# A change to a kernel

A Trainium2 kernel in raw Bass. Each change is traced through the code before it is run; then its result is given, and at the end why.

## The inputs

From the reference program:

~~~python
kernel_name = 'mk_cond_seq_d2_seqx_r2_cb07d2'
~~~

The reference program's inputs, by name, type and shape:

~~~text
x: float32 [32, 128, 512]
cond_2048: float32 [32, 1024]
mask_BxS_ik0: int32 [32, 128]
mask_BxSx1_fk1: float32 [32, 128, 1]
L0_cond_norm_scale: float32 [512]
L0_cond_norm_bias: float32 [512]
L0_cond_Wq: float32 [512, 512]
L0_cond_bq: float32 [512]
L0_cond_Wk: float32 [512, 512]
L0_cond_bk: float32 [512]
L0_cond_Wv: float32 [512, 512]
L0_cond_bv: float32 [512]
L0_cond_film_emb_W: float32 [1024, 1024]
L0_cond_film_emb_b: float32 [1024]
L0_cond_film_norm_scale: float32 [512]
L0_cond_film_norm_bias: float32 [512]
L0_cond_film_out_W: float32 [512, 512]
L0_cond_film_out_b: float32 [512]
L1_cond_ln_w: float32 [512]
L1_cond_ln_b: float32 [512]
L1_cond_Wq: float32 [512, 512]
L1_cond_bq: float32 [512]
L1_cond_Wk: float32 [512, 512]
L1_cond_bk: float32 [512]
L1_cond_Wv: float32 [512, 512]
L1_cond_bv: float32 [512]
L1_cond_W_emb: float32 [1024, 1024]
L1_cond_b_emb: float32 [1024]
L1_cond_ln2_w: float32 [512]
L1_cond_ln2_b: float32 [512]
L1_cond_W_out: float32 [512, 512]
L1_cond_b_out: float32 [512]
~~~

## The kernel

This version passes the check below. Parts that the changes do not touch are left out, as marked.

~~~python
from contextlib import ExitStack
import concourse.bass as bass
from concourse import mybir
F32 = mybir.dt.float32
F32R = mybir.dt.float32r
I32 = mybir.dt.int32
ALU = mybir.AluOpType
ACT = mybir.ActivationFunctionType
AX = mybir.AxisListType
P = 128
VECTORS = ["norm_scale", "norm_bias", "bk", "film_scale", "film_bias", "film_b"]
MATS = ["k", "v", "q", "o"]
EPS = 1e-5
BIG = 2.0 ** 127
HUGE = 3.0e38
def build_blocks(nc, x, cond, mask0, mask1, weights, film_w, vec_rows, bias_rows, out):
    B, T, D = x.shape
    E = cond.shape[1]
    C = D // P
    EC = E // P
    NT = 2 * B
    PAIR = 2 * T
    Q = P // 32
    HEAD = [D // 16, D // 8]
    NSTEP = NT
    VROWS = vec_rows.shape[0] // 2
    assert T == P and C == 4 and E == 2 * D
    row_of, at = {}, 0
    for name in VECTORS:
        row_of[name] = at
        at += (2 * D if name == "film_b" else D) // P
    assert at == VROWS
    ctx = ExitStack()
    with ctx:
        def sb(name, shape, dt=F32):
            return ctx.enter_context(nc.sbuf_tensor(name, shape, dt))
        def sem(name):
            return ctx.enter_context(nc.semaphore(name))
        X = sb("X", [P, B, D])
        WH = [sb(f"WH_{m}", [P, C, D], F32R) for m in MATS]
        WL = [sb(f"WL_{m}", [P, C, D], F32R) for m in MATS]
        STAGE = sb("STAGE", [P, C, D])
        XN = sb("XN", [P, 2, 2 * P])
        XF = sb("XF", [P, 2, PAIR])
        XH = [sb(f"XH{n}", [P, C, PAIR], F32R) for n in range(2)]
        XL = [sb(f"XL{n}", [P, C, PAIR], F32R) for n in range(2)]
        SK = [sb(f"SK{n}", [P, C, PAIR]) for n in range(2)]
        SQ = [sb(f"SQ{n}", [P, D]) for n in range(2)]
        VV = sb("VV", [P, 3, D + 16])
        EK = sb("EK", [P, D])
        EQ = sb("EQ", [P, D])
        ATT = sb("ATT", [P, 2, 2 * (P + Q)])
        YN = sb("YN", [P, D])
        Z = sb("Z", [P, D])
        H = sb("H", [P, D])
        HH = sb("HH", [P, D], F32R)
        HL = sb("HL", [P, D], F32R)
        BB = sb("BB", [P, 3, D])
        MB = [sb(f"MB{n}", [P, PAIR]) for n in range(2)]
        ident = sb("ident", [P, P])
        VALID = [sb(f"VALID{l}", [P, B]) for l in range(2)]
        CT = sb("CT", [P, EC, B])
        G = sb("G", [P, C, B])
        U = sb("U", [P, C, B])
        FA = [sb(f"FA{l}", [P, C, B]) for l in range(2)]
        FC = [sb(f"FC{l}", [P, C, B]) for l in range(2)]
        VC = sb("VC", [P, 2 * VROWS])
        CP = sb("CP", [P, D])
        FOLD = sb("FOLD", [P, B])
        half = sb("half", [P, 1])
        RING = 8
        BNX, BNY = sb("BNX", [P, 6]), sb("BNY", [P, 6])
        MVX = sb("MVX", [P, RING, 2])
        RSX = sb("RSX", [P, RING])
        VEX = sb("VEX", [P, 1])
        MVY = sb("MVY", [P, 2])
        RSY = sb("RSY", [P, 1])
        VEY = sb("VEY", [P, 1])
        KM = sb("KM", [P, 2, 2])
        KB = sb("KB", [P, 2, 2])
        QM = sb("QM", [P, D // min(HEAD)])
        AB = sb("AB", [P, C, 32])
        RK = sb("RK", [P, C, 1])
        RQ = sb("RQ", [P, 16])
        ones = EK[:, 0:P]
        VR = H[0:2 * VROWS, 0:P]
        COND = SK[1][0:B, :, :].rearrange("b c n -> b (c n)")
        CTH = [Z[0:B, :], EQ[0:B, :]]
        MI = SQ[1][0:B, 0:T].bitcast(I32)
        MF = SQ[1][0:B, T:2 * T]
        MT = SQ[1][0:B, 2 * T:3 * T]
        STAGES = [STAGE, X[:, 8:12, :], X[:, 12:16, :]] + [STAGE] * 5
        FQ = 2 * D // 4
        FILM0 = X[:, 16:32, :].rearrange("p (k h) n -> p k (h n)", h=2)
        FILM1 = STAGE[:, :, :].rearrange("p c (h n) -> p (c h) n", h=2)
        PS = ctx.enter_context(nc.psum_tensor("PS", [P, 8, 512], F32))
        B_K, B_VO, B_Q, B_XK, B_TQ, B_TY, B_ATT = 0, 1, 2, 3, 4, 5, 6
        XLOADS = [(0, 1), (1, 1), (2, 2), (4, 4), (8, 4), (12, 4), (16, 8), (24, 8)]
        ld_x = [sem(f"ld_x{n}") for n in range(len(XLOADS))]
        ld_w = [sem(f"ld_w{n}") for n in range(4)]
        ld_wc = [[sem(f"ld_w{n}_{c}") for c in range(C)] for n in range(4, 8)]
        low_w = [[sem(f"low_w{n}_{c}") for c in range(C)] for n in range(8)]
        ld_film = [sem(f"ld_film{n}") for n in range(6)]
        ld_vec, ld_mask, ld_cond = sem("ld_vec"), sem("ld_mask"), sem("ld_cond")
        ld_bias = [sem(f"ld_bias{n}") for n in range(6)]
        ld_mb = [sem(f"ld_mb{n}") for n in range(2)]
        st_out = sem("st_out")
        pool_const, pool_x, pool_y = sem("pool_const"), sem("pool_x"), sem("pool_y")
        pool_own, pool_bo = sem("pool_own"), sem("pool_bo")
        pool_mb, pool_q = sem("pool_mb"), sem("pool_q")
        pe_vec, pe_cond, pe_valid, pe_count = sem("pe_vec"), sem("pe_cond"), sem("pe_valid"), sem("pe_count")
        pe_k, pe_v, pe_q, pe_o = sem("pe_k"), sem("pe_v"), sem("pe_q"), sem("pe_o")
        pe_tk, pe_tq, pe_ty, pe_a = sem("pe_tk"), sem("pe_tq"), sem("pe_ty"), sem("pe_a")
        pe_att, pe_y, pe_film = sem("pe_att"), sem("pe_y"), sem("pe_film")
        pe_fold, act_cp = sem("pe_fold"), sem("act_cp")
        act_cond, act_w = sem("act_cond"), sem("act_w")
        act_ek, act_eq, act_z, act_t = sem("act_ek"), sem("act_eq"), sem("act_z"), sem("act_t")
        act_v, act_hh, act_xf, act_xh = sem("act_v"), sem("act_hh"), sem("act_xf"), sem("act_xh")
        dve_v, dve_q = sem("dve_v"), sem("dve_q")
        dve_vec, dve_cond, dve_mask = sem("dve_vec"), sem("dve_cond"), sem("dve_mask")
        dve_ks, dve_qm, dve_stat = sem("dve_ks"), sem("dve_qm"), sem("dve_stat")
        dve_xn, dve_xl, dve_x = sem("dve_xn"), sem("dve_xl"), sem("dve_x")
        dve_att, dve_yr, dve_ystat, dve_yn = sem("dve_att"), sem("dve_yr"), sem("dve_ystat"), sem("dve_yn")
        dve_mask_rows, dve_valid = sem("dve_mask_rows"), sem("dve_valid")
        dve_h, dve_hl, dve_film, dve_own = sem("dve_h"), sem("dve_hl"), sem("dve_film"), sem("dve_own")
        def vec(l, name, c0=0, n=C):
            r = l * VROWS + row_of[name] + c0
            return VC[:, r:r + n]
        def x_load_of(tile):
            return next(n for n, (a, k) in enumerate(XLOADS) if a <= tile < a + k)
        FILM_STEPS = [(0, 0, D), (0, D, D)] + [(1, n * FQ, FQ) for n in range(4)]
        FILM_SLOTS = [1, 2, 6, 9, 12, 15]
        def stats_at(s):
            return [s + 4] if s + 4 < NT else []
        LOW_ON_DVE = [range(C), range(C), [3], [], range(2), range(2, C), range(C), []]
        SPLIT_MID, SPLIT_LATE, SPLIT_END = {31: [4], 32: [6]}, {31: [5]}, {1: [3], 34: [7]}
        LAST_USE = {4: pe_k, 5: pe_v, 6: pe_q, 7: pe_o}
        SLOTS = range(NT)
        t0, t1, t2 = NT - 3, NT - 2, NT - 1
        DRAIN = [("turn", t1), ("attention", t1), ("heads", t1), ("turn_y", t0), ("turn", t2), ("film", t0),
                 ("mix", t1), ("y", t1), ("attention", t2), ("heads", t2), ("h", t0), ("norm_y", t1), ("mix", t2),
                 ("turn_y", t1), ("film", t1), ("h_low", t0), ("output", t0), ("y", t2), ("h", t1), ("norm_y", t2),
                 ("turn_y", t2), ("film", t2), ("h_low", t1), ("output", t1), ("add_x", t0), ("h", t2),
                 ("add_x", t1), ("h_low", t2), ("output", t2), ("add_x", t2)]
        def bank_out(o):
            return {t1: B_K, t2: B_Q}.get(o, B_VO)
        def with_ones(l, i):
            n = HEAD[l] * (D + 16) // D
            return VV[:, i % 3, :].rearrange("p (h n) -> p h n", n=n)[:, :, 0:1 + HEAD[l]]
        def wait_weights(eng, w, c):
            if w >= 4:
                eng.wait_ge(ld_wc[w - 4][c], 16)
            elif c == 0:
                eng.wait_ge(ld_w[w], 16)
        def low_on_pool(w):
            return [c for c in range(C) if c not in LOW_ON_DVE[w]]
        def split_low(eng, w, chunks):
            for c in chunks:
                wait_weights(eng, w, c)
                eng.wait_ge(act_w, C * w + c + 1)
                eng.tensor_tensor(WL[w % 4][:, c, :], STAGES[w][:, c, :], WH[w % 4][:, c, :].bitcast(F32),
                                  ALU.subtract).then_inc(low_w[w][c], 1)
        def load_mask(eng, g):
            l, r = divmod(g, B // 2)
            src = (mask0, mask1)[l].rearrange("(g t) n -> g (t n)", t=2)[r:r + 1]
            dst = MB[g % 2][:, :].bitcast(I32) if l == 0 else MB[g % 2][:, :]
            eng.dma_start(dst, src.partition_broadcast(P)).then_inc(ld_mb[g % 2], 16)
        block = ctx.enter_context(nc.Block())
        @block.sync
        def _(eng):
            def load_x(n):
                a, k = XLOADS[n]
                eng.dma_start(X[:, a:a + k, :], x[a:a + k].rearrange("b t d -> t b d")).then_inc(ld_x[n], 16)
            def load_w(w):
                src = weights[w // 4][w % 4].rearrange("(c p) n -> p c n", p=P)
                if w < 4:
                    eng.dma_start(STAGES[w][:, :, :], src).then_inc(ld_w[w], 16)
                else:
                    for c in range(C):
                        if w > 4:
                            eng.wait_ge(low_w[w - 1][c], 1)
                        eng.dma_start(STAGE[:, c, :], src[:, c, :]).then_inc(ld_wc[w - 4][c], 16)
            def load_film(n):
                l, a, k = FILM_STEPS[n]
                dst = FILM0[:, :, a:a + k] if l == 0 else FILM1
                eng.dma_start(dst, film_w[l].rearrange("(k p) n -> p k n", p=P)[:, :, a:a + k]).then_inc(ld_film[n], 16)
            def wait_split(w):
                for c in range(C):
                    eng.wait_ge(low_w[w][c], 1)
            def load_second_bias(r, used):
                eng.wait_ge(used, B)
                eng.dma_start(BB[:, r, :], bias_rows[3 + r:4 + r].partition_broadcast(P)).then_inc(ld_bias[3 + r], 16)
            def store(b):
                eng.wait_ge(dve_x, B + b + 1)
                eng.dma_start(out[b], X[:, b, :]).then_inc(st_out, 16)
            load_x(0)
            load_x(1)
            load_w(0)
            load_w(1)
            load_w(2)
            load_x(2)
            for r in range(3):
# ... lines 203 to 207 left out
            load_w(3)
            wait_split(1)
            load_x(4)
            wait_split(2)
            load_x(5)
            for s in range(1, NT):
                if s % 2 == 0 and s + 2 < NT:
                    eng.wait_ge(dve_ks, s)
                    load_mask(eng, s // 2 + 1)
                if s == 3:
                    eng.wait_ge(pe_film, 2)
                    load_x(6)
                    load_x(7)
                    wait_split(3)
                for n in range(2, 6):
                    if s == FILM_SLOTS[n - 1] + 1:
                        eng.wait_ge(pe_film, n)
                        load_film(n)
                if s == FILM_SLOTS[-1] + 1:
# ... lines 227 to 241 left out
        def _(eng):
            eng.memset(ident[:, :], 0.0).then_inc(pool_own, 1)
            eng.wait_ge(pool_own, 1)
            eng.affine_select(out=ident[:, :], in_=ident[:, :], compare_op=ALU.not_equal, fill=1.0,
                              base=0, pattern=[[-1, P]], channel_multiplier=1).then_inc(pool_const, 1)
# ... lines 247 to 251 left out
            eng.wait_ge(pool_const, 2)
            own = [1]
            def root(var, plus, out_):
                eng.tensor_scalar(plus, var, EPS, None, ALU.add).then_inc(pool_own, 1)
                own[0] += 1
                eng.wait_ge(pool_own, own[0])
                return eng.tensor_tensor(out_, plus, half[:, :], ALU.pow)
            def root_x(n):
                eng.wait_ge(dve_stat, n + 1)
                root(MVX[:, n % RING, 1:2], VEX[:, :], RSX[:, n % RING:n % RING + 1]).then_inc(pool_x, 1)
                eng.wait_ge(pool_x, n + 1)
            def root_y(j):
                eng.wait_ge(dve_ystat, j + 1)
                root(MVY[:, 1:2], VEY[:, :], RSY[:, :]).then_inc(pool_y, 1)
                eng.wait_ge(pool_y, j + 1)
            def add_bo(i):
                l, b = divmod(i, B)
                eng.wait_ge(dve_xn, 2 * (i // 2) + 2)
                if b == 0:
                    eng.wait_ge(ld_bias[3 * l + 2], 16)
                eng.tensor_tensor(X[:, b, :], X[:, b, :], BB[:, 2, :], ALU.add).then_inc(pool_bo, 1)
            def queries(i):
                w = HEAD[i // B]
                eng.wait_ge(dve_qm, i + 1)
                sq = SQ[i % 2][:, :].rearrange("p (h n) -> p h n", n=w)
                eng.tensor_tensor(sq, sq, QM[:, 0:D // w].unsqueeze(2).to_broadcast([P, D // w, w]), ALU.subtract)\
                   .then_inc(pool_q, 1)
            def mask_of_keys(g):
                eng.wait_ge(ld_mb[g % 2], 16 * (g // 2 + 1))
                mb = MB[g % 2][:, :]
                if g < B // 2:
                    ins = eng.tensor_scalar(mb, mb.bitcast(I32), 1.0, -BIG, ALU.is_equal, ALU.mult)
                else:
                    ins = eng.tensor_scalar(mb, mb, 1.0, 1.0e6, ALU.subtract, ALU.mult)
                ins.then_inc(pool_mb, 1)
            root_x(0)
            root_x(1)
# ... lines 289 to 292 left out
            for s in SLOTS:
                for n in stats_at(s):
                    root_x(n)
                if 0 <= s < NT:
# ... lines 297 to 309 left out
        def _(eng):
# ... lines 311 to 316 left out
            def split_high(w, chunks=range(C)):
                if w in LAST_USE:
                    eng.wait_ge(LAST_USE[w], B)
                for c in chunks:
                    wait_weights(eng, w, c)
                    eng.activation(WH[w % 4][:, c, :], STAGES[w][:, c, :], ACT.Copy).then_inc(act_w, 1)
            def exp_k(j):
                eng.wait_ge(pe_tk, j + 1)
                eng.wait_ge(pe_att, j)
                eng.activation(EK[:, :], PS[:, B_XK, :], ACT.Exp).then_inc(act_ek, 1)
            def exp_q(j):
                eng.wait_ge(pe_tq, j + 1)
                eng.wait_ge(pe_y, j)
                eng.activation(EQ[:, :], PS[:, B_TQ, :], ACT.Exp).then_inc(act_eq, 1)
            def film(o):
                l, b = divmod(o, B)
                eng.wait_ge(pe_ty, o + 1)
                eng.wait_ge(dve_film, 2 if l == 0 else 6)
                eng.wait_ge(dve_h, o)
                for c in range(C):
                    z = eng.activation(Z[:, c * P:c * P + P], PS[:, B_TY, c * P:c * P + P], ACT.Identity,
                                       bias=FC[l][:, c, b:b + 1], scale=FA[l][:, c, b:b + 1])
                z.then_inc(act_z, 1)
                eng.wait_ge(act_z, o + 1)
                eng.wait_ge(dve_hl, o)
                eng.activation(H[:, :], Z[:, :], ACT.Tanh).then_inc(act_t, 1)
            def values(i):
                l, b = divmod(i, B)
                eng.wait_ge(dve_v, i + 1)
                eng.wait_ge(dve_mask, 1)
                v = with_ones(l, i)[:, :, 1:]
                eng.activation(v, v, ACT.Copy, scale=VALID[l][:, b:b + 1]).then_inc(act_v, 1)
            def conditioning_sums(n):
                k = FILM_STEPS[n][2]
                eng.wait_ge(pe_film, n + 1)
                eng.wait_ge(pe_fold, n)
                eng.activation(CP[:, 0:k], PS[:, B_Q, 0:k], ACT.Copy).then_inc(act_cp, 1)
            def h_high(o):
                eng.wait_ge(dve_h, o + 1)
                eng.wait_ge(pe_o, o)
                eng.activation(HH[:, :], H[:, :], ACT.Copy).then_inc(act_hh, 1)
            def x_turned(m):
                g, p = divmod(m, 2)
                l = g // (B // 2)
                eng.wait_ge(pe_a, m + 1)
                if m == 0:
                    eng.wait_ge(dve_vec, 1)
                eng.wait_ge(dve_xl, m)
                eng.wait_ge(act_xh, m)
                for cc in range(2):
                    f = eng.activation(XF[:, cc, :], PS[:, B_XK, cc * PAIR:(cc + 1) * PAIR], ACT.Identity,
                                       bias=vec(l, "norm_bias", 2 * p + cc, 1),
                                       scale=vec(l, "norm_scale", 2 * p + cc, 1))
                f.then_inc(act_xf, 1)
                eng.wait_ge(act_xf, m + 1)
                if g >= 2:
                    eng.wait_ge(pe_q, 2 * g - 2)
                eng.activation(XH[g % 2][:, 2 * p:2 * p + 2, :], XF[:, :, :], ACT.Copy).then_inc(act_xh, 1)
            x_turned(0)
            split_high(0, range(2))
            x_turned(1)
            split_high(0, range(2, C))
            split_high(1)
            eng.wait_ge(ld_cond, 16)
            for n in range(2):
                eng.activation(CTH[n], COND[:, n * D:n * D + D], ACT.Tanh, scale=0.5).then_inc(act_cond, 1)
            split_high(2)
            for s in SLOTS:
# ... lines 385 to 391 left out
                    film(o)
                for w in SPLIT_MID.get(s, []):
                    split_high(w)
                if 0 < i < NT:
                    values(i)
                if 0 <= o < NT:
                    h_high(o)
                if m < NSTEP:
                    x_turned(m)
                if s == 0:
                    values(0)
                for w in SPLIT_LATE.get(s, []) + SPLIT_END.get(s, []):
                    split_high(w)
            for stage, n in DRAIN:
                if stage == "turn":
                    exp_k(n)
                    exp_q(n)
                elif stage == "film":
                    film(n)
                elif stage == "h":
                    h_high(n)
        @block.tensor
        def _(eng):
            def bank(b, a=0, n=512):
                return PS[:, b, a:a + n]
            def split_product(dst, left, right, fresh=None):
                for c in range(C):
                    if fresh is not None:
                        eng.wait_ge(low_w[fresh][c], 1)
                    for a, b in ((0, 0), (0, 1), (1, 0)):
                        mm = eng.matmul(dst, left[a](c), right[b](c), start=(c == 0 and a + b == 0),
                                        stop=(c == C - 1 and a == 1))
                return mm
            def keys(i):
                g, p = divmod(i, 2)
                l = i // B
                eng.wait_ge(act_xh, 2 * g + 2)
                eng.wait_ge(dve_xl, 2 * g + 2)
                eng.wait_ge(dve_ks, i)
                xs = [lambda c: XH[g % 2][:, c, :], lambda c: XL[g % 2][:, c, :]]
                for cc in range(2):
                    f = (2 * p + cc) * P
                    ws = [lambda c: WH[0][:, c, f:f + P], lambda c: WL[0][:, c, f:f + P]]
                    dst = bank(B_K, cc * PAIR, PAIR)
                    mm = split_product(dst, ws, xs, fresh=(4 * l if i % B == 0 and cc == 0 else None))
                mm.then_inc(pe_k, 1)
            def project_x(i, mat, dst, done):
                l, g, t = i // B, i // 2, i % 2
                xs = [lambda c: XH[g % 2][:, c, t * T:t * T + T], lambda c: XL[g % 2][:, c, t * T:t * T + T]]
                ws = [lambda c: WH[mat][:, c, :], lambda c: WL[mat][:, c, :]]
                split_product(dst, xs, ws, fresh=(4 * l + mat if i % B == 0 else None)).then_inc(done, 1)
            def values(i):
                eng.wait_ge(dve_v, i)
                if i >= 4:
                    eng.wait_ge(dve_x, i - 3)
                project_x(i, 1, bank(B_VO), pe_v)
            def queries(i):
                eng.wait_ge(dve_q, i)
                eng.wait_ge(act_cp, sum(s <= i for s in FILM_SLOTS))
                project_x(i, 2, bank(B_Q), pe_q)
            def turn_keys(j):
                g, t = divmod(j, 2)
                eng.wait_ge(dve_ks, 2 * g + 2)
                eng.wait_ge(act_xf, min(j + 4, NSTEP))
                for c in range(C):
                    mm = eng.transpose(bank(B_XK, c * P, P), SK[g % 2][:, c, t * T:t * T + T], ident[:, :])
                mm.then_inc(pe_tk, 1)
            def turn_queries(j):
                eng.wait_ge(pool_q, j + 1)
                eng.wait_ge(act_eq, j)
                for c in range(C):
                    mm = eng.transpose(bank(B_TQ, c * P, P), SQ[j % 2][:, c * P:c * P + P], ident[:, :])
                mm.then_inc(pe_tq, 1)
            def turn_y(o):
                eng.wait_ge(dve_yn, o + 1)
                eng.wait_ge(act_z, o)
                eng.wait_ge(dve_film, sum(s < o + 3 for s in FILM_SLOTS))
                for c in range(C):
                    mm = eng.transpose(bank(B_TY, c * P, P), YN[:, c * P:c * P + P], ident[:, :])
                mm.then_inc(pe_ty, 1)
            def attention(j):
                w = HEAD[j // B]
                eng.wait_ge(act_ek, j + 1)
                eng.wait_ge(act_v, j + 1)
                eng.wait_ge(dve_yr, j)
                v = with_ones(j // B, j)
                for c in range(C):
                    for f in range(0, P, w):
                        mm = eng.matmul(PS[f:f + w, B_ATT, c * (w + 1):(c + 1) * (w + 1)],
                                        EK[:, c * P + f:c * P + f + w], v[:, (c * P + f) // w, :],
                                        start=True, stop=True, tile_position=(0, f))
                mm.then_inc(pe_att, 1)
            def mix(j):
                eng.wait_ge(act_eq, j + 1)
                eng.wait_ge(dve_att, j + 1)
                W = P + Q
                for c in range(C):
                    mm = eng.matmul(bank(B_ATT + c // 2, (c % 2) * W, W), EQ[:, c * P:c * P + P],
                                    ATT[:, c // 2, (c % 2) * W:(c % 2 + 1) * W], start=True, stop=True)
                mm.then_inc(pe_y, 1)
            def output(o):
                l = o // B
                eng.wait_ge(act_hh, o + 1)
                eng.wait_ge(dve_hl, o + 1)
                eng.wait_ge(dve_v, min(o + 4, NT))
                if o == NT - 3:
                    eng.wait_ge(dve_x, o)
                hs = [lambda c: HH[:, c * P:c * P + P], lambda c: HL[:, c * P:c * P + P]]
                ws = [lambda c: WH[3][:, c, :], lambda c: WL[3][:, c, :]]
                split_product(bank(bank_out(o)), hs, ws, fresh=(4 * l + 3 if o % B == 0 else None)).then_inc(pe_o, 1)
            def turn_x(m):
                eng.wait_ge(dve_xn, m + 1)
                eng.wait_ge(act_xf, m)
                if m >= 4:
                    eng.wait_ge(act_ek, m - 3)
                for cc in range(2):
                    for t in range(2):
                        mm = eng.transpose(bank(B_XK, cc * PAIR + t * T, T), XN[:, t, cc * P:cc * P + P], ident[:, :])
                mm.then_inc(pe_a, 1)
            def conditioning(n):
                l, a, k = FILM_STEPS[n]
                eng.wait_ge(ld_film[n], 16)
                eng.wait_ge(dve_cond, 2)
                eng.wait_ge(dve_q, FILM_SLOTS[n])
                w = FILM0[:, :, a:a + k] if l == 0 else FILM1
                for c in range(EC):
                    g = c % 4
                    mm = eng.matmul(PS[g * B:(g + 1) * B, B_Q, 0:k], CT[:, c, :], w[:, c, :],
                                    start=(c < 4), stop=(c >= EC - 4), tile_position=(0, g * B))
                mm.then_inc(pe_film, 1)
            def conditioning_fold(n):
                eng.wait_ge(act_cp, n + 1)
                eng.wait_ge(act_z, max(FILM_SLOTS[n] - 2, 0))
                for c in range(FILM_STEPS[n][2] // P):
                    mm = eng.matmul(bank(B_TY, c * B, B), CP[:, c * P:c * P + P], FOLD[:, :], start=True, stop=True)
                mm.then_inc(pe_fold, 1)
# ... lines 528 to 533 left out
            for s in SLOTS:
# ... lines 535 to 539 left out
                if 0 <= j < NT:
                    turn_keys(j)
                    turn_queries(j)
                if 0 <= o < NT:
                    turn_y(o)
                if 0 <= i < NT:
                    values(i)
                if 0 <= j < NT:
                    attention(j)
                if 1 <= s and m < NSTEP:
                    turn_x(m)
                if s == 0:
                    eng.wait_ge(dve_mask_rows, 1)
                    for l in range(2):
                        mm = eng.transpose(bank(B_TY, (EC + l) * B, B), MT if l == 0 else MF, ident[0:B, 0:B])
                    mm.then_inc(pe_valid, 1)
                if s in FILM_SLOTS:
                    conditioning_fold(FILM_SLOTS.index(s))
                if 0 <= i < NT:
# ... lines 559 to 585 left out
        def _(eng):
            own = [0]
            def then(ins):
                own[0] += 1
                ins.then_inc(dve_own, 1)
                eng.wait_ge(dve_own, own[0])
            def stat_x(n):
                if n < B:
                    if n in [a for a, _ in XLOADS]:
                        eng.wait_ge(ld_x[x_load_of(n)], 16)
                else:
                    eng.wait_ge(dve_x, n - B + 1)
                then(eng.bn_stats(BNX[:, :], X[:, n % B, :]))
                if n >= RING:
                    eng.wait_ge(pool_x, n - RING + 1)
                eng.bn_aggr(MVX[:, n % RING, :], BNX[:, :]).then_inc(dve_stat, 1)
                eng.wait_ge(dve_stat, n + 1)
            def norm_x(m):
                g, p = divmod(m, 2)
                eng.wait_ge(pool_x, 2 * g + 2)
                eng.wait_ge(pe_a, m)
                for t in range(2):
                    n = 2 * g + t
                    r = n % RING
                    ins = eng.tensor_scalar(XN[:, t, :], X[:, n % B, 2 * p * P:2 * (p + 1) * P], MVX[:, r, 0:1],
                                            RSX[:, r:r + 1], ALU.subtract, ALU.mult)
                ins.then_inc(dve_xn, 1)
            def x_low(m):
                g, p = divmod(m, 2)
                eng.wait_ge(act_xh, m + 1)
                if g >= 2:
                    eng.wait_ge(pe_q, 2 * g - 2)
                dst = slice(2 * p, 2 * p + 2)
                eng.tensor_tensor(XL[g % 2][:, dst, :], XF[:, :, :], XH[g % 2][:, dst, :].bitcast(F32),
                                  ALU.subtract).then_inc(dve_xl, 1)
            def keys(i):
                l, g, p = i // B, i // 2, i % 2
                eng.wait_ge(pe_k, i + 1)
                eng.wait_ge(pool_mb, g + 1)
                if g >= 2:
                    eng.wait_ge(pe_tk, 2 * g - 2)
                sk = SK[g % 2][:, 2 * p:2 * p + 2, :]
                then(eng.tensor_tensor(sk, PS[:, B_K, :].rearrange("p (c n) -> p c n", c=2),
                                       MB[g % 2][:, :].unsqueeze(1).to_broadcast([P, 2, PAIR]), ALU.add))
                then(eng.tensor_reduce(KM[:, :, :].rearrange("p c t -> p (c t)"),
                                       sk.rearrange("p c (t n) -> p (c t) n", t=2), AX.X, ALU.max))
                bk = vec(l, "bk", 2 * p, 2)
                then(eng.tensor_tensor(KB[:, :, :], KM[:, :, :], bk.unsqueeze(2).to_broadcast([P, 2, 2]), ALU.add))
                for cc in range(2):
                    half_sk = sk[:, cc, :].rearrange("p (t n) -> p t n", t=2)
                    ins = eng.scalar_tensor_tensor(
                        out=half_sk, in0=half_sk, scalar=bk[:, cc:cc + 1],
                        in1=KB[:, cc, :].unsqueeze(2).to_broadcast([P, 2, T]), op0=ALU.add, op1=ALU.subtract)
                ins.then_inc(dve_ks, 1)
            def queries(i):
                w = HEAD[i // B]
                eng.wait_ge(pe_q, i + 1)
                if i % B == 0:
                    eng.wait_ge(ld_bias[3 * (i // B) + 1], 16)
                if i >= 2:
                    eng.wait_ge(pe_tq, i - 1)
                eng.tensor_tensor(SQ[i % 2][:, :], PS[:, B_Q, :], BB[:, 1, :], ALU.add).then_inc(dve_q, 1)
                eng.wait_ge(dve_q, i + 1)
                sq = SQ[i % 2][:, :].rearrange("p (h n) -> p h n", n=w)
                eng.wait_ge(pool_q, i)
                eng.tensor_reduce(QM[:, 0:D // w], sq, AX.X, ALU.max).then_inc(dve_qm, 1)
            def values(i):
                eng.wait_ge(pe_v, i + 1)
                if i % B == 0:
                    eng.wait_ge(ld_bias[3 * (i // B)], 16)
                if i >= 3:
                    eng.wait_ge(pe_att, i - 2)
                w = HEAD[i // B]
                eng.tensor_tensor(with_ones(i // B, i)[:, :, 1:], PS[:, B_VO, :].rearrange("p (h n) -> p h n", n=w),
                                  BB[:, 0, :].rearrange("p (h n) -> p h n", n=w), ALU.add).then_inc(dve_v, 1)
            def heads(j):
# ... lines 662 to 675 left out
                for a in range(0, P, w):
# ... lines 677 to 679 left out
                    else:
                        ins = eng.tensor_tensor(own_block,
                                                ps[a:a + w, :, 1:].rearrange("p (b c) n -> p b c n", b=2),
                                                RK[a:a + w, :, :].rearrange("p (b c) n -> p b c n", b=2)
                                                .to_broadcast([w, 2, 2, w]), ALU.mult)
                ins.then_inc(dve_att, 1)
            def mixed(j):
                eng.wait_ge(pe_y, j + 1)
# ... lines 688 to 691 left out
                eng.tensor_tensor(YN[:, :].rearrange("p (b h n) -> p b h n", b=2, n=32),
                                  PS[:, B_ATT:B_ATT + 2, Q:Q + 2 * P].rearrange("p b (h n) -> p b h n", n=32),
                                  RQ[:, :].rearrange("p (b h) -> p b h", b=2).unsqueeze(3).to_broadcast([P, 2, 8, 32]),
                                  ALU.mult).then_inc(dve_yr, 1)
                eng.wait_ge(dve_yr, j + 1)
                then(eng.bn_stats(BNY[:, :], YN[:, :]))
                eng.wait_ge(pool_y, j)
                eng.bn_aggr(MVY[:, :], BNY[:, :]).then_inc(dve_ystat, 1)
            def norm_y(j):
                eng.wait_ge(dve_ystat, j + 1)
                eng.wait_ge(pool_y, j + 1)
                eng.tensor_scalar(YN[:, :], YN[:, :], MVY[:, 0:1], RSY[:, :], ALU.subtract, ALU.mult)\
                   .then_inc(dve_yn, 1)
            def h_mul(o):
                eng.wait_ge(act_t, o + 1)
                eng.scalar_tensor_tensor(out=H[:, :], in0=H[:, :], scalar=1.0, in1=Z[:, :],
                                         op0=ALU.add, op1=ALU.mult).then_inc(dve_h, 1)
            def h_low(o):
                eng.wait_ge(act_hh, o + 1)
                eng.wait_ge(dve_h, o + 1)
                eng.wait_ge(pe_o, o)
                eng.tensor_tensor(HL[:, :], H[:, :], HH[:, :].bitcast(F32), ALU.subtract).then_inc(dve_hl, 1)
            def add_x(o):
                eng.wait_ge(pe_o, o + 1)
                b = o % B
                eng.wait_ge(pool_bo, o + 1)
                eng.tensor_tensor(X[:, b, :], PS[:, bank_out(o), :], X[:, b, :], ALU.add).then_inc(dve_x, 1)
            def conditioning(n):
                l, a, k = FILM_STEPS[n]
                c0, cn = a % D // P, k // P
                eng.wait_ge(pe_fold, n + 1)
                ps = PS[:, B_TY, 0:cn * B].rearrange("p (c b) -> p c b", c=cn)
                here = slice(c0, c0 + cn)
                def wide(v):
                    return v.unsqueeze(2).to_broadcast([P, cn, B])
                if a < D:
                    then(eng.scalar_tensor_tensor(out=G[:, here, :], in0=ps, scalar=1.0,
                                                  in1=wide(vec(l, "film_b", c0, cn)), op0=ALU.add, op1=ALU.add))
                    last = eng.scalar_tensor_tensor(out=FA[l][:, here, :], in0=G[:, here, :], scalar=0.5,
                                                    in1=wide(vec(l, "film_scale", c0, cn)), op0=ALU.mult, op1=ALU.mult)
                else:
                    then(eng.tensor_tensor(U[:, here, :], ps, wide(vec(l, "film_b", C + c0, cn)), ALU.add))
                    then(eng.tensor_tensor(G[:, here, :], G[:, here, :], wide(vec(l, "film_bias", c0, cn)), ALU.mult))
                    then(eng.tensor_tensor(G[:, here, :], G[:, here, :], U[:, here, :], ALU.add))
                    last = eng.tensor_scalar(FC[l][:, here, :], G[:, here, :], 0.5, None, ALU.mult)
                last.then_inc(dve_film, 1)
            def start():
                eng.wait_ge(pool_const, 5)
                for g in range(Q):
                    a, z = 32 * g, 32 * g + 32
                    eng.memset(ATT[a:z, :, g:g + 1], 1.0)
                    eng.memset(ATT[a:z, :, 2 * P + Q + g:2 * P + Q + g + 1], 1.0)
                eng.tensor_reduce(FOLD[:, :], ident[:, :].rearrange("p (g b) -> p b g", b=B), AX.X, ALU.add)
            def start_masks():
                eng.wait_ge(ld_mask, 32)
                eng.tensor_scalar(MT, MI, 1.0, None, ALU.not_equal).then_inc(dve_mask_rows, 1)
            def start_valid():
                eng.wait_ge(pe_valid, 1)
                eng.tensor_copy(VALID[1][:, :], PS[:, B_TY, (EC + 1) * B:(EC + 2) * B])
                eng.tensor_copy(VALID[0][:, :], PS[:, B_TY, EC * B:(EC + 1) * B]).then_inc(dve_valid, 1)
            def start_cond():
                eng.wait_ge(act_cond, 2)
                for n in range(2):
                    half_c = COND[:, n * D:n * D + D]
                    ins = eng.scalar_tensor_tensor(out=half_c, in0=CTH[n], scalar=1.0, in1=half_c,
                                                   op0=ALU.add, op1=ALU.mult)
                ins.then_inc(dve_cond, 1)
            def start_count():
                eng.wait_ge(pe_count, 1)
                u = U[:, 0, :]
                then(eng.tensor_scalar(u, PS[:, B_TQ, 0:B], 0.0, HUGE, ALU.is_equal, ALU.mult))
                then(eng.tensor_scalar(u, u, HUGE, 0.0, ALU.mult, ALU.mult))
                eng.wait_ge(dve_valid, 1)
                eng.tensor_tensor(VALID[0][:, :], VALID[0][:, :], u, ALU.add).then_inc(dve_mask, 1)
                eng.wait_ge(pe_cond, 1)
                eng.tensor_scalar(CT[:, :, :], PS[:, B_TY, 0:EC * B].rearrange("p (k b) -> p k b", k=EC), 0.5, None,
                                  ALU.mult).then_inc(dve_cond, 1)
            start()
            stat_x(0)
            stat_x(1)
            eng.wait_ge(pe_vec, 1)
            eng.tensor_copy(VC[:, :], PS[:, B_TY, 0:2 * VROWS]).then_inc(dve_vec, 1)
            norm_x(0)
            norm_x(1)
            x_low(0)
            split_low(eng, 0, range(2))
            x_low(1)
            split_low(eng, 0, range(2, C))
            start_masks()
            split_low(eng, 1, LOW_ON_DVE[1])
            stat_x(2)
            stat_x(3)
            start_cond()
            for s in SLOTS:
                i, j, o, m = s, s - 2, s - 3, s + 2
                if 0 < s and m < NSTEP:
                    norm_x(m)
                if 0 <= i < NT:
                    keys(i)
                if s == 0:
                    split_low(eng, 2, LOW_ON_DVE[2])
                    values(i)
                    norm_x(m)
                    start_valid()
                    start_count()
                for n in stats_at(s):
                    stat_x(n)
                if 0 <= o < NT:
                    h_mul(o)
                for w in SPLIT_MID.get(s, []):
                    split_low(eng, w, LOW_ON_DVE[w])
                if 1 <= i < NT:
                    values(i)
                if 0 <= j < NT:
                    heads(j)
                if 0 <= o < NT:
                    h_low(o)
                if 0 < s and m < NSTEP:
                    x_low(m)
                if s in FILM_SLOTS:
                    conditioning(FILM_SLOTS.index(s))
                if 0 <= j < NT:
                    mixed(j)
                if 0 <= i < NT:
                    queries(i)
                for w in SPLIT_LATE.get(s, []):
                    split_low(eng, w, LOW_ON_DVE[w])
                if s == 0:
                    x_low(m)
# ... lines 821 to 826 left out
            for stage, n in DRAIN:
                if stage == "heads":
                    heads(n)
                elif stage == "y":
                    mixed(n)
                elif stage == "norm_y":
                    norm_y(n)
                elif stage == "h":
                    h_mul(n)
                elif stage == "h_low":
                    h_low(n)
                elif stage == "add_x":
                    add_x(n)
def kernel(**inputs):
    import numpy as np
    import concourse.bacc as bacc
    from concourse.bass_utils import run_bass_kernel_spmd
    a = {k: np.asarray(v) for k, v in inputs.items()}
# ... lines 845 to 854 left out
        "x": a["x"], "cond": a["cond_2048"],
        "mask0": a["mask_BxS_ik0"], "mask1": a["mask_BxSx1_fk1"].reshape(a["mask_BxS_ik0"].shape),
        "vec_rows": np.concatenate([g[v] for g in got for v in VECTORS]).reshape(-1, P),
        "bias_rows": np.stack([g[v] for g in got for v in ("bv", "bq", "bo")]),
    }
    for l, g in enumerate(got):
        for m in MATS:
            arrays[f"w{m}{l}"] = g[m]
        arrays[f"film{l}"] = g["film"]
    nc = bacc.Bacc("TRN2", target_bir_lowering=False, num_devices=1)
    arrays = {f"in_{k}": np.ascontiguousarray(v) for k, v in arrays.items()}
    ap = {k[3:]: nc.dram_tensor(k, v.shape, mybir.dt.from_np(v.dtype), kind="ExternalInput").ap()
          for k, v in arrays.items()}
    out = nc.dram_tensor("out_x", a["x"].shape, F32, kind="ExternalOutput").ap()
    build_blocks(nc, ap["x"], ap["cond"], ap["mask0"], ap["mask1"],
                 [[ap[f"w{m}{l}"] for m in MATS] for l in range(2)], [ap["film0"], ap["film1"]],
                 ap["vec_rows"], ap["bias_rows"], out)
    r = run_bass_kernel_spmd(nc, [arrays], core_ids=[0])
    return r.results[0]["out_x"]
~~~

## The check

Each version is built for the chip and then run in the instruction-level simulator with its race detector on. The run must end, and the outputs must be finite and agree with the reference within bounds. A version can fail by a data race, a semaphore race, a deadlock, NaN or inf, wrong values, a read of memory that it has not written, or a refusal by the build. The simulator fills memory that was never written with NaN and refuses most reads of bytes that still belong to an earlier tile. The race detector takes semaphore waits and drains, with what follows from them, as order. Queue order serves between TensorE's matmuls and transposes, except in the row-tile case below; on another engine it does not order a compute instruction's write after an earlier compute instruction's read, whatever the distance. It also counts as data races, when nothing orders them, two engines on one PSUM bank and 32-partition quadrant, reads included; two matmuls from different row tiles of one tiling mode into one bank and quadrant; and two Pool instructions in which different Q7 cores both read or both write the same 16 partitions, the cores being counted from each operand's start partition. A wait on an engine's compute instruction covers its earlier compute instructions. Most reads of SBUF or PSUM bytes last written under another tensor's name are refused, padding included.

## Change 1, to the kernel above

~~~diff
--- before.py
+++ after.py
@@ -40,7 +40,9 @@
         WH = [sb(f"WH_{m}", [P, C, D], F32R) for m in MATS]
         WL = [sb(f"WL_{m}", [P, C, D], F32R) for m in MATS]
         STAGE = sb("STAGE", [P, C, D])
-        XN = sb("XN", [P, 2, 2 * P])
+        XN = sb("XN", [P, 2, D])
+        XS = sb("XS", [P, Q, 2, C, 32])
+        XT = sb("XT", [P, Q, 2, C, 32])
         XF = sb("XF", [P, 2, PAIR])
         XH = [sb(f"XH{n}", [P, C, PAIR], F32R) for n in range(2)]
         XL = [sb(f"XL{n}", [P, C, PAIR], F32R) for n in range(2)]
@@ -73,6 +75,7 @@
         MVX = sb("MVX", [P, RING, 2])
         RSX = sb("RSX", [P, RING])
         VEX = sb("VEX", [P, 1])
+        NBX = sb("NBX", [P, RING])
         MVY = sb("MVY", [P, 2])
         RSY = sb("RSY", [P, 1])
         VEY = sb("VEY", [P, 1])
@@ -120,6 +123,7 @@
         dve_vec, dve_cond, dve_mask = sem("dve_vec"), sem("dve_cond"), sem("dve_mask")
         dve_ks, dve_qm, dve_stat = sem("dve_ks"), sem("dve_qm"), sem("dve_stat")
         dve_xn, dve_xl, dve_x = sem("dve_xn"), sem("dve_xl"), sem("dve_x")
+        act_xn, dve_xs, ld_xt = sem("act_xn"), sem("dve_xs"), [sem(f"ld_xt{n}") for n in range(2)]
         dve_att, dve_yr, dve_ystat, dve_yn = sem("dve_att"), sem("dve_yr"), sem("dve_ystat"), sem("dve_yn")
         dve_mask_rows, dve_valid = sem("dve_mask_rows"), sem("dve_valid")
         dve_h, dve_hl, dve_film, dve_own = sem("dve_h"), sem("dve_hl"), sem("dve_film"), sem("dve_own")
@@ -130,8 +134,15 @@
             return next(n for n, (a, k) in enumerate(XLOADS) if a <= tile < a + k)
         FILM_STEPS = [(0, 0, D), (0, D, D)] + [(1, n * FQ, FQ) for n in range(4)]
         FILM_SLOTS = [1, 2, 6, 9, 12, 15]
+        FIRST = 2
+        XT_DMAS = Q * Q
         def stats_at(s):
-            return [s + 4] if s + 4 < NT else []
+            return [4, 5] if s == 0 else [s + 5] if s + 5 < NT else []
+        def norm_at(s):
+            return stats_at(s)
+        def block_turn_at(s):
+            g = (s + 3) // 2
+            return [g] if s % 2 == 1 and FIRST <= g < NT // 2 else []
         LOW_ON_DVE = [range(C), range(C), [3], [], range(2), range(2, C), range(C), []]
         SPLIT_MID, SPLIT_LATE, SPLIT_END = {31: [4], 32: [6]}, {31: [5]}, {1: [3], 34: [7]}
         LAST_USE = {4: pe_k, 5: pe_v, 6: pe_q, 7: pe_o}
@@ -190,6 +201,13 @@
             def load_second_bias(r, used):
                 eng.wait_ge(used, B)
                 eng.dma_start(BB[:, r, :], bias_rows[3 + r:4 + r].partition_broadcast(P)).then_inc(ld_bias[3 + r], 16)
+            def place_blocks(g):
+                eng.wait_ge(dve_xs, g - FIRST + 1)
+                eng.wait_ge(act_xf, 2 * g)
+                for tq in range(Q):
+                    for fq in range(Q):
+                        eng.dma_start(XT[32 * fq:32 * fq + 32, tq, :, :, :], XS[32 * tq:32 * tq + 32, fq, :, :, :])\
+                           .then_inc(ld_xt[g % 2], 16)
             def store(b):
                 eng.wait_ge(dve_x, B + b + 1)
                 eng.dma_start(out[b], X[:, b, :]).then_inc(st_out, 16)
@@ -214,6 +232,8 @@
                 if s % 2 == 0 and s + 2 < NT:
                     eng.wait_ge(dve_ks, s)
                     load_mask(eng, s // 2 + 1)
+                for g in block_turn_at(s):
+                    place_blocks(g)
                 if s == 3:
                     eng.wait_ge(pe_film, 2)
                     load_x(6)
@@ -258,7 +278,17 @@
                 return eng.tensor_tensor(out_, plus, half[:, :], ALU.pow)
             def root_x(n):
                 eng.wait_ge(dve_stat, n + 1)
-                root(MVX[:, n % RING, 1:2], VEX[:, :], RSX[:, n % RING:n % RING + 1]).then_inc(pool_x, 1)
+                r = n % RING
+                if n - RING >= 2 * FIRST:
+                    eng.wait_ge(act_xn, n - RING - 2 * FIRST + 1)
+                if n < 2 * FIRST:
+                    root(MVX[:, r, 1:2], VEX[:, :], RSX[:, r:r + 1]).then_inc(pool_x, 1)
+                else:
+                    root(MVX[:, r, 1:2], VEX[:, :], RSX[:, r:r + 1]).then_inc(pool_own, 1)
+                    own[0] += 1
+                    eng.wait_ge(pool_own, own[0])
+                    eng.tensor_scalar(NBX[:, r:r + 1], MVX[:, r, 0:1], RSX[:, r:r + 1], -1.0, ALU.mult, ALU.mult)\
+                       .then_inc(pool_x, 1)
                 eng.wait_ge(pool_x, n + 1)
             def root_y(j):
                 eng.wait_ge(dve_ystat, j + 1)
@@ -266,7 +296,10 @@
                 eng.wait_ge(pool_y, j + 1)
             def add_bo(i):
                 l, b = divmod(i, B)
-                eng.wait_ge(dve_xn, 2 * (i // 2) + 2)
+                if i < 2 * FIRST:
+                    eng.wait_ge(dve_xn, 2 * (i // 2) + 2)
+                else:
+                    eng.wait_ge(act_xn, i - 2 * FIRST + 1)
                 if b == 0:
                     eng.wait_ge(ld_bias[3 * l + 2], 16)
                 eng.tensor_tensor(X[:, b, :], X[:, b, :], BB[:, 2, :], ALU.add).then_inc(pool_bo, 1)
@@ -358,13 +391,20 @@
             def x_turned(m):
                 g, p = divmod(m, 2)
                 l = g // (B // 2)
-                eng.wait_ge(pe_a, m + 1)
+                if g < FIRST:
+                    eng.wait_ge(pe_a, m + 1)
+                elif p == 0:
+                    eng.wait_ge(ld_xt[g % 2], 16 * XT_DMAS * ((g - FIRST) // 2 + 1))
                 if m == 0:
                     eng.wait_ge(dve_vec, 1)
                 eng.wait_ge(dve_xl, m)
                 eng.wait_ge(act_xh, m)
                 for cc in range(2):
-                    f = eng.activation(XF[:, cc, :], PS[:, B_XK, cc * PAIR:(cc + 1) * PAIR], ACT.Identity,
+                    if g < FIRST:
+                        src = PS[:, B_XK, cc * PAIR:(cc + 1) * PAIR].rearrange("p (t q n) -> p t q n", t=2, q=Q)
+                    else:
+                        src = XT[:, :, :, 2 * p + cc, :].rearrange("p q t n -> p t q n")
+                    f = eng.activation(XF[:, cc, :].rearrange("p (t q n) -> p t q n", t=2, q=Q), src, ACT.Identity,
                                        bias=vec(l, "norm_bias", 2 * p + cc, 1),
                                        scale=vec(l, "norm_scale", 2 * p + cc, 1))
                 f.then_inc(act_xf, 1)
@@ -372,6 +412,16 @@
                 if g >= 2:
                     eng.wait_ge(pe_q, 2 * g - 2)
                 eng.activation(XH[g % 2][:, 2 * p:2 * p + 2, :], XF[:, :, :], ACT.Copy).then_inc(act_xh, 1)
+            def norm_x(n):
+                g, t = divmod(n, 2)
+                eng.wait_ge(pool_x, n + 1)
+                if g == FIRST:
+                    eng.wait_ge(pe_a, 2 * FIRST)
+                else:
+                    eng.wait_ge(dve_xs, g - FIRST)
+                r = n % RING
+                eng.activation(XN[:, t, :], X[:, n % B, :], ACT.Identity, bias=NBX[:, r:r + 1],
+                               scale=RSX[:, r:r + 1]).then_inc(act_xn, 1)
             x_turned(0)
             split_high(0, range(2))
             x_turned(1)
@@ -398,6 +448,9 @@
                     h_high(o)
                 if m < NSTEP:
                     x_turned(m)
+                if s > 0:
+                    for n in (norm_at(0) if s == 1 else []) + norm_at(s):
+                        norm_x(n)
                 if s == 0:
                     values(0)
                 for w in SPLIT_LATE.get(s, []) + SPLIT_END.get(s, []):
@@ -452,7 +505,8 @@
             def turn_keys(j):
                 g, t = divmod(j, 2)
                 eng.wait_ge(dve_ks, 2 * g + 2)
-                eng.wait_ge(act_xf, min(j + 4, NSTEP))
+                eng.wait_ge(act_xf, 2 * FIRST)
+                eng.wait_ge(act_ek, j)
                 for c in range(C):
                     mm = eng.transpose(bank(B_XK, c * P, P), SK[g % 2][:, c, t * T:t * T + T], ident[:, :])
                 mm.then_inc(pe_tk, 1)
@@ -502,8 +556,6 @@
             def turn_x(m):
                 eng.wait_ge(dve_xn, m + 1)
                 eng.wait_ge(act_xf, m)
-                if m >= 4:
-                    eng.wait_ge(act_ek, m - 3)
                 for cc in range(2):
                     for t in range(2):
                         mm = eng.transpose(bank(B_XK, cc * PAIR + t * T, T), XN[:, t, cc * P:cc * P + P], ident[:, :])
@@ -546,7 +598,7 @@
                     values(i)
                 if 0 <= j < NT:
                     attention(j)
-                if 1 <= s and m < NSTEP:
+                if 1 <= s and m < 2 * FIRST:
                     turn_x(m)
                 if s == 0:
                     eng.wait_ge(dve_mask_rows, 1)
@@ -607,9 +659,17 @@
                 for t in range(2):
                     n = 2 * g + t
                     r = n % RING
-                    ins = eng.tensor_scalar(XN[:, t, :], X[:, n % B, 2 * p * P:2 * (p + 1) * P], MVX[:, r, 0:1],
+                    ins = eng.tensor_scalar(XN[:, t, 0:2 * P], X[:, n % B, 2 * p * P:2 * (p + 1) * P], MVX[:, r, 0:1],
                                             RSX[:, r:r + 1], ALU.subtract, ALU.mult)
                 ins.then_inc(dve_xn, 1)
+            def turn_blocks(g):
+                eng.wait_ge(act_xn, 2 * (g - FIRST) + 2)
+                if g > FIRST:
+                    eng.wait_ge(ld_xt[(g - 1) % 2], 16 * XT_DMAS * ((g - 1 - FIRST) // 2 + 1))
+                for t in range(2):
+                    ins = eng.transpose(XS[:, :, t, :, :].rearrange("p q c n -> p c q n"),
+                                        XN[:, t, :].rearrange("p (c q n) -> p c q n", c=C, q=Q))
+                ins.then_inc(dve_xs, 1)
             def x_low(m):
                 g, p = divmod(m, 2)
                 eng.wait_ge(act_xh, m + 1)
@@ -784,10 +844,12 @@
             start_cond()
             for s in SLOTS:
                 i, j, o, m = s, s - 2, s - 3, s + 2
-                if 0 < s and m < NSTEP:
+                if 0 < s and m < 2 * FIRST:
                     norm_x(m)
                 if 0 <= i < NT:
                     keys(i)
+                for g in block_turn_at(s) if s > 1 else []:
+                    turn_blocks(g)
                 if s == 0:
                     split_low(eng, 2, LOW_ON_DVE[2])
                     values(i)
@@ -808,6 +870,8 @@
                     h_low(o)
                 if 0 < s and m < NSTEP:
                     x_low(m)
+                for g in block_turn_at(s) if s == 1 else []:
+                    turn_blocks(g)
                 if s in FILM_SLOTS:
                     conditioning(FILM_SLOTS.index(s))
                 if 0 <= j < NT:
@@ -861,7 +925,7 @@
         for m in MATS:
             arrays[f"w{m}{l}"] = g[m]
         arrays[f"film{l}"] = g["film"]
-    nc = bacc.Bacc("TRN2", target_bir_lowering=False, num_devices=1)
+    nc = bacc.Bacc("TRN2", target_bir_lowering=False, num_devices=1, dynamic_dma_scratch_size=4096)
     arrays = {f"in_{k}": np.ascontiguousarray(v) for k, v in arrays.items()}
     ap = {k[3:]: nc.dram_tensor(k, v.shape, mybir.dt.from_np(v.dtype), kind="ExternalInput").ap()
           for k, v in arrays.items()}
~~~

### Trace

1. The hunks, in order.
   - XN grows to [P,2,512]; XS and XT are new, [P,4,2,4,32]; NBX is new, [P,8].
   - New semaphores are act_xn, dve_xs and ld_xt[0..1].
   - `stats_at` becomes [4,5] at s=0, then s+5; `norm_at`, `block_turn_at`, FIRST=2 and XT_DMAS=16 are new.
   - Sync gains `place_blocks`, 16 DMAs XS to XT.
   - Pool `root_x` also makes NBX = -mean*rstd; `add_bo` waits on act_xn from i=4.
   - ACT `x_turned` reads XT for g>=2; ACT gains `norm_x`, which writes XN.
   - PE `turn_keys` now waits act_xf 4 and act_ek j; `turn_x` stops at m=3 and loses its act_ek wait.
   - DVE `norm_x` stops at m=3; `turn_blocks` is added, at slot 1 after x_low and otherwise after keys.
   - The builder takes `dynamic_dma_scratch_size=4096`.

2. Space, in bytes per partition, with D=512, B=32.
   - X 65536, WH+WL 65536, STAGE 8192, XN 2048, XF 2048, XH+XL+SK 24576, SQ 4096, VV 6336, EK+EQ 4096, ATT 2112.
   - YN, Z, H, HH, HL 10240; BB 6144; MB 2048; ident 512; VALID 256; CT 1024; G+U 1024; FA+FC 2048; VC 224; CP 2048; FOLD 128; small ones about 856.
   - Sum 211128, under the about 208 KiB that 229376-16384 leaves.
   - The change adds 2048+4096+4096+32 = 10272, giving 221400. With a 4096 scratch the room is about 225,100, so about 3,700 remain, more than padding of some fifteen small tensors would take. Whether Pool issues DMAs is in left-out lines.

3. Does the data land in the right place? The transpose gives XS[32tq+a, q, t, c, b] = XN[32tq+b, t, 128c+32q+a], the Vector engine working in 32×32 blocks as the Trainium skill's VectorE page says. The DMA gives XT[32fq+a, tq, t, c, b] = XS[32tq+a, fq, t, c, b]. So XT's partition is the feature in chunk c and (tq,b) is the token. `src = XT[:, :, :, 2 * p + cc, :].rearrange("p q t n -> p t q n")` fills XF at t*128+q*32+n. Values agree with the old PE route. Each DMA moves 32 partitions by 256 contiguous elements on both sides; partitions sit in dim 0.

4. Is XN safe? DVE writes XN[:, t, 0:256] for m=0..3, and PE reads it. ACT's first write waits `pe_a, 2 * FIRST` = 4, past turn_x(3). For g=3 it waits dve_xs 1, past both transposes of g=2, since the increment sits on the second. turn_blocks(g) waits act_xn 2(g-2)+2: g=2 gives 2 (n=4,5), g=16 gives 30 (n=33), g=31 gives 60 (n=63). All 512 columns of both t are written.

5. XS and XT reuse. turn_blocks(3) waits ld_xt[0] at 256, all 16 DMAs of g=2; turn_blocks(4) waits ld_xt[1] at 256; turn_blocks(5) waits ld_xt[0] at 512. XT overwrite waits `act_xf, 2 * g`, which is the last read of group g-1, and that read followed its ld_xt wait. Closed.

6. Can ld_xt be met by foreign increments? The DMA page warns about two DMAs sharing a semaphore. Here every wait asks for the total of all 16, and the g+2 batch is issued only after act_xf 2g+4 and dve_xs for g+2, both past the waits of g on ACT and DVE. No partial count is used.

7. Ring buffers. root_x(12) waits act_xn 1, which is norm_x(4), the reader of slot 4. root_x(8..11) overwrites RSX slots 0..3, read by DVE norm_x(0..3); its dve_stat wait lies behind those reads. NBX reads RSX after a pool_own wait, and reads MVX before pool_x; stat_x(n) waits pool_x n-7. NBX slots 4..7 and 0..3 are written before norm_x by pool_x n+1; n<4 never reads NBX.

8. X. norm_x reads X after pool_x, which follows dve_stat, which follows the load or add_x. `add_bo(i)` waits act_xn i-3, precisely norm_x(i); for i<4 dve_xn reaches 4. add_x waits pool_bo, so the ACT read precedes both writes.

9. PSUM bank 3. turn_x(0..3) are read by x_turned(0..3); `turn_keys` waits act_xf 4 and act_ek j, so exp_k(j-1) has read the bank. turn_keys first comes at slot 2, after turn_x(3) at slot 1. The dropped act_ek wait only served m>=4.

10. Deadlock, slot 1. ACT: x_turned(3), norm_x(4), norm_x(5), norm_x(6), split_high(3). norm_x(6) needs root_x(6), first in Pool's slot 1, fed by stat_x(6) on DVE, and needs dve_xs 1. DVE reaches turn_blocks(2) after x_low(3), which needs x_turned(3) only. Had the turn stood after keys at slot 1, act_xn 2 would wait on pe_a 4; the special placement avoids stalling there. Sync then issues 16 DMAs, and ACT slot 2 reads 256.

11. Slot 3, 31 and 59. At s=3 DVE turn_blocks(3) needs act_xn 4, norm_x(7) from ACT slot 2, and ld_xt[0]=256. norm_x(8) at ACT slot 3 needs dve_xs 2, turned early in DVE slot 3. At s=31 turn_blocks(17) needs norm_x(35) from slot 30; norm_x(36) precedes split_high(5). At s=59 turn_blocks(31) needs norm_x(63) from slot 58. stat_x(32) at s=27 needs add_x(0), far earlier. Sync waits for act_xf s+3, x_turned(s+2) of the same ACT slot. Where the second-layer loads sit on sync is left out; the printed lines show no cycle.

12. Operands. The transpose is SBUF to SBUF fp32 with patterns of three free dims; the ACT source has three free dims and [P,1] bias and scale. Pool's tensor_scalar takes one pointer and one immediate, in SBUF only. Whether the builder's vector transpose takes that shape cannot be read here; nothing printed forbids it.

13. Weighing: no fault was met. The riskiest access is the overwrite of the single XT by the next 16 DMAs, closed by `eng.wait_ge(act_xf, 2 * g)`. The remaining doubt is the builder's view of the transpose and scratch. The forecast is a pass.

Verdict before the run: it passes the check (chance of passing: 76 in 100).

### Result

The version passed the check. It also gave the right result on a Trainium2 chip.

## Why change 1 passed

A near version deadlocked:

~~~text
DeadlockException: Deadlock detected!
simulate(): machine quiescent with 12 timeline(s) still parked — deadlock:
  Core 0: ACT waits for DVE, DVE waits for ACT.
  Core 0: ACT is stuck at I-2035 (EventSemaphore, just before kernel.py:381): dve_v (Sem212) is 1 and must be >= 2. DVE I-11540 (TensorTensor, kernel.py:719) would add 1, but comes 5 instructions after I-11533, where DVE is stuck; 62 more instructions would add to it.
  Core 0: DVE is stuck at I-11533 (StreamTranspose, kernel.py:670): act_xn (Sem223) is 0 and must be >= 2. ACT I-2046 (Activation, kernel.py:423) would add 1, but comes 7 instructions after I-2035, where ACT is stuck; 59 more instructions would add to it.
[cut]
~~~

From that version to this one:

~~~diff
--- before.py
+++ after.py
@@ -849,5 +849,5 @@
                 if 0 <= i < NT:
                     keys(i)
-                for g in block_turn_at(s):
+                for g in block_turn_at(s) if s > 1 else []:
                     turn_blocks(g)
                 if s == 0:
@@ -871,4 +871,6 @@
                 if 0 < s and m < NSTEP:
                     x_low(m)
+                for g in block_turn_at(s) if s == 1 else []:
+                    turn_blocks(g)
                 if s in FILM_SLOTS:
                     conditioning(FILM_SLOTS.index(s))
~~~

The place most easily broken is slot 1 on the Vector queue. `turn_blocks(2)` waits act_xn 2, which norm_x(4) and norm_x(5) raise. ACT skips them in slot 0 and runs them in slot 1 (`norm_at(0) if s == 1`), after `values(i)` and `x_turned(m)`. ACT's values(1) begins with `eng.wait_ge(dve_v, i + 1)`, so dve_v 2, which the Vector queue raises in its own slot-1 values(1).

The near version put the turn straight after `keys(i)`, ahead of that values(1). Its message gives exactly this cycle: ACT stuck with dve_v at 1, the StreamTranspose stuck with act_xn at 0, and the TensorTensor that would add 1 five instructions behind it.

In the passing version `block_turn_at(s) if s == 1` stands after `x_low(m)`, so values(1) and x_low(3) are already issued. From slot 3 on the early place is safe: turn_blocks(g) at slot s needs norm_x(s+4), which ACT runs in slot s-1.

The rule comes from the code and the message: both queues issue in program order, so a wait ahead of an increment that its partner needs earlier in its own queue than the increment waited for blocks both. The passing version also gave the right result on the chip; no chip run of the near version is shown.

The trace in hindsight. Step 10 decided it: it saw that the special slot-1 placement matters, but named the wrong wait. Its ACT list "x_turned(3), norm_x(4), norm_x(5), norm_x(6)" omits values(1), which comes before all of these and waits dve_v 2. "act_xn 2 would wait on pe_a 4" is true of norm_x(4)'s own wait but is not what closes the cycle: turn_x(3) needs dve_xn 4, raised before `keys(i)` on the Vector queue, and the message shows ACT at dve_v, 1 against 2.

The other steps' numbers recount correctly, 221400 bytes included. Step 11's "far earlier" for add_x(0) and its sync order rested partly on left-out lines. The result settles the doubts over the transpose operand and the 4096 scratch.

To carry over. When a cross-engine producer and consumer are added inside a slot loop, list every call of each engine in the first slot, unchanged ones included, and check that no wait precedes an increment its partner needs earlier in its own queue.
